# A change to a kernel

A Trainium2 kernel in raw Bass. Each change is traced through the code before it is run; then its result is given, and at the end why.

## The inputs

From the reference program:

~~~python
kernel_name = 'mk_flamingo_gated_d1_seqx_r2_1afa08'
~~~

The reference program's inputs, by name, type and shape:

~~~text
x: float32 [4, 2048, 512]
ctx_1024: float32 [4, 77, 512]
g_xattn: float32 [1]
g_ffn: float32 [1]
L0_xattn_ln_gamma: float32 [512]
L0_xattn_ln_beta: float32 [512]
L0_xattn_w_q: float32 [512, 1024]
L0_xattn_w_kv: float32 [512, 2048]
L0_xattn_w_out: float32 [1024, 512]
L0_xattn_b_out: float32 [512]
L0_xattn_gate: float32 [1]
L0_ffn_gate_w: float32 [10, 512]
L0_ffn_gate_b: float32 [10]
L0_ffn_expert_w: float32 [8, 512, 512]
L0_ffn_expert_b: float32 [8, 512]
~~~

## The kernel

This version passes the check below. Parts that the changes do not touch are left out, as marked.

~~~python
from contextlib import ExitStack
import concourse.bass as bass
from concourse import mybir
from concourse.alu_op_type import AluOpType as ALU
F32 = mybir.dt.float32
F16 = mybir.dt.float16
I32 = mybir.dt.int32
U32 = mybir.dt.uint32
ACT = mybir.ActivationFunctionType
AX_X = mybir.AxisListType.X
P = 128
D = 512
DT = D // P
HEADS = 16
DH = 64
INNER = HEADS * DH
PAIRS = INNER // P
BATCH = 4
SEQ = 2048
KEYS = 77
TOKENS = BATCH * SEQ
TILES = TOKENS // P
TPB = SEQ // P
COLS = HEADS * KEYS
KT = -(-COLS // P)
# ... lines 26 to 28 left out
BANK_HEADS = (6, 5, 5)
HEAD0 = (0, 6, 11)
PT_GROUPS = ((0, 4), (4, 8), (8, 10))
EPS = 1e-5
EXPERTS = 8
GATES = EXPERTS + 2
TOP_K = 2
# ... lines 36 to 39 left out
TABLE_ROWS = TABLE_TILES * P
# ... lines 41 to 53 left out
PRODUCTS = ((0, 0), (0, 1), (1, 0))
REGION = DT * 2 * COLS
# ... lines 56 to 58 left out
def load_u(engine, u_sb, u_dram, b, g):
# ... lines 60 to 62 left out
    yield engine.dma_start(u_sb[:, k0:whole], u[k0 * P:whole * P].rearrange("(k p) l n -> p k l n", p=P))
    if k1 == KT:
        first = (KT - 1) * P
        yield engine.dma_start(u_sb[0:LAST, KT - 1], u[first:COLS, 0:1].broadcast_to([LAST, 2, D]))
        yield engine.dma_start(u_sb[LAST:P, KT - 1, 0], u[first:first + ROOM, 1])
        yield engine.dma_start(u_sb[LAST:LAST_LO, KT - 1, 1], u[first + ROOM:COLS, 1])
class Rows:
    def __init__(self, stack, nc):
        def sb(name, shape, dt=F32):
            return stack.enter_context(nc.sbuf_tensor(name, shape, dt))
        def sem(name):
            return stack.enter_context(nc.semaphore(name))
# ... lines 75 to 84 left out
        self.z_parts = sb("z_parts", [P, 2, 2, D], F16)
        self.zT = sb("zT", [P, 2, 2, DT, P], F16)
        self.gate_parts = sb("gate_parts", [P, DT, 2, GATES], F16)
# ... lines 88 to 95 left out
        self.spread_ready = sem("spread_ready")
        self.rstd_ready = sem("rstd_ready")
        self.z_ready = sem("z_ready")
        self.affine_done = sem("affine_done")
# ... lines 100 to 108 stand in the diff
    MEASURED, NORMALIZED, SPLIT, TURNED, THIRD = 2, 5, 9, 13, 15
    C_SCALE, W16, V_SCALE = 16.0, 64.0, 16.0
    K_SCALE, WQ_SCALE = 2.0, M_SCALE * DH ** -0.5 / 2.0
    KV_CHUNKS, WQ_CHUNKS, WOUT_CHUNKS = 4, 2, 2
    PER_CHUNK = PAIRS // WOUT_CHUNKS
    PAIR_KEYS = 2 * KEYS
    TWOS = PAIRS // 2
    KD = KT // 2
    NU = BATCH * KD
    CK = BATCH * KEYS
    HALVES = (slice(0, DH), slice(DH, P))
    SEQ = [("ctx", n) for n in range(DT // 2)] + [("k", n) for n in range(TWOS)] + [("gates", 0)]
    SEQ += [("wq", n) for n in range(TWOS)]
    SEQ += [("v", n) for n in range(TWOS)] + [("m", n) for n in range(PAIRS)]
    for n in range(NU):
        SEQ += [("u", n)]
        SEQ += [("m", PAIRS + k) for k in range(n * (DT - 1) * PAIRS // NU, (n + 1) * (DT - 1) * PAIRS // NU)]
    AT = {job: n for n, job in enumerate(SEQ)}
    with ExitStack() as stack:
        def sb(name, shape, dt=F32):
            return stack.enter_context(nc.sbuf_tensor(name, shape, dt))
        def sem(name):
            return stack.enter_context(nc.semaphore(name))
        CHUNK = 2 * DT * D
# ... lines 133 to 135 left out
        def as_raw(chunk):
            return chunk.bitcast(F32).rearrange("p (t n) -> p t n", t=DT)
        def as_parts(chunk):
            return chunk.rearrange("p (l t n) -> p l t n", l=2, t=DT)
        k_parts = arena[:, 0:2 * PAIRS * CK].rearrange("p (l m c) -> p l m c", l=2, m=PAIRS)
# ... lines 141 to 144 left out
        ctxT = arena[:, at:at + 2 * DT * CK].rearrange("p (l t c) -> p l t c", l=2, t=DT)
        at = REGION // 2 + CHUNK
        fill = arena[:, at:at + 2 * FILL * 4].bitcast(F32).rearrange("p (r w) -> p r w", w=4)
        ones_row = arena[0:1, at + 2 * FILL * 4:at + 2 * FILL * 4 + KEYS]
        lent = u_sb[:].rearrange("p k l n -> p (k l n)")
        ctx_sb = lent[0:KEYS, 0:2 * BATCH * D].bitcast(F32).rearrange("p (b d) -> p b d", b=BATCH)
        raw_wout = lent[:, 0:2 * PAIRS * D].bitcast(F32).rearrange("p (m n) -> p m n", m=PAIRS)
        at = 2 * PAIRS * D
# ... lines 153 to 155 left out
        wout_parts = sb("wout_parts", [P, PAIRS, 2, D], F16)
        u_stage = sb("u_stage", [P, US, 2, 2, D], F16)
        wq_parts = sb("wq_parts", [P, 2, PAIRS, D], F16)
        bias_parts = sb("bias_parts", [1, 2, D], F16)
        gates, tanhs = row.gates, row.tanhs
        u_gain = sb("u_gain", [P, 1])
        tanh_half = sb("tanh_half", [P, 1])
        banks = [stack.enter_context(nc.psum_tensor(f"fold{i}", [P, 2, 512], F32)) for i in range(NB)]
        ident_in = sem("ident_in")
        ctx_in = sem("ctx_in")
        kv_in = [sem(f"kv_in{i}") for i in range(KV_CHUNKS)]
        wq_in = [sem(f"wq_in{i}") for i in range(WQ_CHUNKS)]
        wout_in = [sem(f"wout_in{i}") for i in range(WOUT_CHUNKS)]
        small_in = sem("small_in")
        gate_rows_in = sem("gate_rows_in")
# ... lines 171 to 181 left out
        product_ready = sem("product_ready")
        hi_ready = sem("hi_ready")
        lo_ready = sem("lo_ready")
# ... lines 185 to 192 left out
        def head_of(to, h):
            return to[:, :, h * KEYS:(h + 1) * KEYS]
        def job(what, n):
            bank = banks[AT[what, n] % NB]
            keys = bank[:, :, 0:CK]
# ... lines 198 to 202 left out
            if what == "gates":
                return [(row.gate_parts[:, :, 0, :], row.gate_parts[:, :, 1, :],
                         bank[:, 0, 0:DT * GATES].rearrange("p (t g) -> p t g", t=DT), G_SCALE)]
            if what == "wq":
                return [(wq_parts[:, 0, two], wq_parts[:, 1, two], bank[:], WQ_SCALE)]
            if what == "v":
                return [(head_of(v_block[half, 0], 4 * n + 2 * k + a), head_of(v_block[half, 1], 4 * n + 2 * k + a),
                         bank[half, k, 0:CK].rearrange("p (b j) -> p b j", b=BATCH), V_SCALE / (C_SCALE * W16))
                        for k in range(2) for a, half in enumerate(HALVES)]
            if what == "m":
                t, m = divmod(n, PAIRS)
                hi, lo = (m_all[:, :, t, part, m * PAIR_KEYS:(m + 1) * PAIR_KEYS].rearrange("p b (a j) -> p a b j", a=2)
# ... lines 215 to 217 left out
            to = u_sb[:, two] if q is None else u_stage[:, q % US]
            return [(to[:, :, 0], to[:, :, 1], bank[:], u_gain[:])]
        def u_pieces(n):
# ... lines 221 to 227 left out
            return [(stage[:, 0], u_sb[:, k]),
                    (stage[0:LAST, 1, 0:1].broadcast_to([LAST, 2, D]), u_sb[0:LAST, k + 1]),
                    (stage[0:ROOM, 1, 1], u_sb[LAST:P, k + 1, 0]),
                    (stage[ROOM:LAST, 1, 1], u_sb[LAST:LAST_LO, k + 1, 1])]
        def u_stores(slot, last):
            return 16 * sum(len(u_pieces(n)) for n in range(NU) if staged(n) in range(slot, last + 1, US))
        row.u_stores = [u_stores(s, NU) for s in range(US)]
        block = stack.enter_context(nc.Block())
        @block.sync
        def _(sp):
            def load_columns(to, src, c, signal):
                sp.dma_start(to, src[:, c * D:(c + 1) * D].rearrange("(t p) n -> p t n", p=P)).then_inc(signal, 16)
            sp.dma_start(ident[:], identity).then_inc(ident_in, 16)
# ... lines 241 to 245 left out
            sp.dma_start(gate_rows[:], gate_w).then_inc(gate_rows_in, 16)
# ... lines 247 to 251 left out
            sp.dma_start(gates[:, 2:3], g_ffn.rearrange("(a b) -> a b", a=1).broadcast_to([P, 1])).then_inc(small_in, 16)
            sp.dma_start(bias[:], b_out.rearrange("(a d) -> a d", a=1)).then_inc(small_in, 16)
            sp.wait_ge(product_ready, AT["ctx", DT // 2 - 1] + 1)
# ... lines 255 to 259 left out
            sp.dma_start(table.rearrange("(p c r) w -> p c (r w)", p=P, c=FILLS),
                         fill.rearrange("p r w -> p (r w)").unsqueeze(1).broadcast_to([P, FILLS, FILL * 4]),
                         ).then_inc(table_clear, 16)
            sp.dma_start(row.gamma[:], ln_gamma.rearrange("(a d) -> a d", a=1).broadcast_to([P, D])).then_inc(
                row.affine_in, 16)
            sp.dma_start(row.beta[:], ln_beta.rearrange("(a d) -> a d", a=1).broadcast_to([P, D])).then_inc(
                row.affine_in, 16)
            for i in range(2):
                sp.dma_start(row.x_ln[:, i, :], x_in[i * P:(i + 1) * P, :]).then_inc(row.x_ln_in[i], 16)
            for n in range(NU):
                if staged(n) is not None:
                    sp.wait_ge(hi_ready, AT["u", n] + 1)
                    sp.wait_ge(lo_ready, AT["u", n] + 1)
                if n == NORMALIZED:
                    for i in range(2):
# ... lines 275 to 284 stand in the diff
            sp.wait_ge(u_stored[0], u_stores(0, 0))
            sp.wait_ge(table_clear, 16)
        @block.tensor
        def _(pe):
            def bank(n):
                if n >= NB:
                    pe.wait_ge(hi_ready, n - NB + 1)
                    pe.wait_ge(lo_ready, n - NB + 1)
                return banks[n % NB]
            def turn_ctx(n, out):
                for t in range(2):
                    for b in range(BATCH):
                        last = pe.transpose(out[:, t, b * KEYS:(b + 1) * KEYS],
                                            ctx_sb[:, b, (2 * n + t) * P:(2 * n + t + 1) * P], ident[0:KEYS, 0:KEYS])
                return last
            def project(m, out):
                c, col = divmod(m * P, D)
                for h in range(2):
                    pe.wait_ge(kvw_hi_ready, 2 * c + h + 1)
                    pe.wait_ge(kvw_lo_ready, 2 * c + h + 1)
                    for k in range(2):
                        for t in range(2 * h, 2 * h + 2):
                            for wp, cp in PRODUCTS:
                                last = pe.matmul(out[:, k, 0:CK], kvw_parts[c][:, wp, t, col + k * P:col + (k + 1) * P],
                                                 ctxT[:, cp, t, :], start=(t == 0 and (wp, cp) == PRODUCTS[0]),
                                                 stop=(t == DT - 1 and (wp, cp) == PRODUCTS[-1]))
                return last
            def turn_gates(out):
                pe.wait_ge(gate_rows_in, 16)
                for t in range(DT):
                    last = pe.transpose(out[:, 0, t * GATES:(t + 1) * GATES], gate_rows[:, t * P:(t + 1) * P],
                                        ident[0:GATES, 0:GATES])
                return last
            def turn_wq(n, out):
                c, col = divmod(2 * n * P, D)
                pe.wait_ge(wq_in[c], 16)
                for k in range(2):
                    for t in range(DT):
                        last = pe.transpose(out[:, k, t * P:(t + 1) * P], raw_wq[c][:, t, col + k * P:col + (k + 1) * P],
                                            ident[:])
                return last
            def multiply_m(n, out):
                t, m = divmod(n, PAIRS)
                for wp, kp in PRODUCTS:
                    for a, half in enumerate(HALVES):
                        last = pe.matmul(out[:, a, 0:CK], wq_parts[half, wp, m, t * P:(t + 1) * P], k_parts[half, kp, m, :],
                                         start=((wp, kp) == PRODUCTS[0]), stop=((wp, kp) == PRODUCTS[-1]))
                return last
            def multiply_u(n, out):
# ... lines 334 to 337 left out
                for k in range(2 * j, 2 * j + 2):
# ... lines 339 to 343 left out
                    for m in range((keys - 1) // PAIR_KEYS, k * P // PAIR_KEYS - 1, -1):
                        mine = P if (m + 1) * PAIR_KEYS >= keys else (m + 1) * PAIR_KEYS - k * P
                        for vp, wp in PRODUCTS:
                            last = pe.matmul(out[0:mine, k - 2 * j, :], v_block[:, vp, b, k * P:k * P + mine],
                                             wout_parts[:, m, wp, :],
                                             start=((vp, wp) == PRODUCTS[0]), stop=((vp, wp) == PRODUCTS[-1]))
                            if k == 0 and (vp, wp) == PRODUCTS[0]:
# ... lines 351 to 356 stand in the diff
                out = bank(at)
                if what == "ctx":
                    last = turn_ctx(n, out)
                elif what == "k":
                    if n == 0:
                        pe.wait_ge(hi_ready, AT["ctx", DT // 2 - 1] + 1)
                        pe.wait_ge(lo_ready, AT["ctx", DT // 2 - 1] + 1)
# ... lines 364 to 368 left out
                elif what == "v":
                    last = project(PAIRS + 2 * n, out)
                elif what == "m":
                    if n < PAIRS:
                        pe.wait_ge(hi_ready, AT["wq", n // 2] + 1)
                        pe.wait_ge(lo_ready, AT["wq", n // 2] + 1)
                    last = multiply_m(n, out)
                else:
                    if n == 0:
                        pe.wait_ge(hi_ready, AT["v", TWOS - 1] + 1)
# ... lines 379 to 384 stand in the diff
        ORDER = [step for job_ in SEQ for step in [job_] + AFTER.get(job_, [])]
        @block.scalar
        def _(act):
            act.wait_ge(row.half_ready, 1)
            act.activation(tanh_half[:], row.minus_half[:], ACT.Tanh)
            for what, n in ORDER:
# ... lines 391 to 395 left out
                if what == "wout":
                    pairs = slice(n * PER_CHUNK, (n + 1) * PER_CHUNK)
                    act.wait_ge(wout_in[n], 16)
                    act.mul(wout_parts[:, pairs, 0, :], raw_wout[:, pairs], W16).then_inc(wout_hi_ready, 1)
# ... lines 400 to 409 left out
                if what == "u":
                    if n == 0:
                        act.wait_ge(gain_ready, 1)
                    if n == SPLIT:
                        for i in range(2):
                            act.wait_ge(row.affine_done, i + 1)
                            act.copy(row.z_parts[:, i, 0, :], row.z[:, i, :]).then_inc(row.z_hi_ready, 1)
# ... lines 417 to 419 left out
                act.wait_ge(product_ready, AT[what, n] + 1)
                for hi, lo, sums, scale in job(what, n):
                    last = act.activation(hi, sums, ACT.Copy, scale=scale)
                last.then_inc(hi_ready, 1)
        @block.vector
        def _(dve):
# ... lines 426 to 435 left out
            dve.memset(ones16[:], 1.0)
            dve.wait_ge(ident_in, 16)
            dve.tensor_copy(ident16[:], ident[:])
            for what, n in ORDER:
# ... lines 440 to 476 left out
                dve.wait_ge(hi_ready, AT[what, n] + 1)
# ... lines 478 to 482 left out
                last.then_inc(lo_ready, 1)
        @block.gpsimd
        def _(pool):
# ... lines 486 to 489 left out
            for c in range(WOUT_CHUNKS):
                pairs = slice(c * PER_CHUNK, (c + 1) * PER_CHUNK)
                pool.wait_ge(wout_hi_ready, c + 1)
                pool.tensor_scalar(raw_wout[:, pairs], raw_wout[:, pairs], W16, None, ALU.mult).then_inc(wout_scaled, 1)
                pool.wait_ge(wout_scaled, c + 1)
                pool.tensor_tensor(wout_parts[:, pairs, 1, :], raw_wout[:, pairs], wout_parts[:, pairs, 0, :],
# ... lines 496 to 500 left out
            for i in range(2):
                pool.wait_ge(row.z_hi_ready, i + 1)
                pool.tensor_tensor(row.z_parts[:, i, 1, :], row.z[:, i, :], row.z_parts[:, i, 0, :],
                                   ALU.subtract).then_inc(row.z_lo_ready, 1)
            pool.wait_ge(row.spread_ready, 3)
            pool.tensor_tensor(row.rstd[:, 0], row.spread[:, 0], row.minus_half[:], ALU.pow).then_inc(row.rstd_ready, 1)
def attend(nc, ident, ident16, x_in, u_dram, m_all, u_sb, comb, gate_b,
           ln, table, placed, ones16, expert_w, w_parts, listing, expert_b, expert_bias, bias_in):
    with ExitStack() as stack:
        def sb(name, shape, dt=F32):
            return stack.enter_context(nc.sbuf_tensor(name, shape, dt))
        def psum(name, shape, dt=F32):
            return stack.enter_context(nc.psum_tensor(name, shape, dt))
        def sem(name):
            return stack.enter_context(nc.semaphore(name))
        w_raw = sb("w_raw", [P, 2, D // 2])
        gamma, beta, x_ln, z, z_parts, zT = ln.gamma, ln.beta, ln.x_ln, ln.z, ln.z_parts, ln.zT
        stats, moments, spread, rstd, minus_half = ln.stats, ln.moments, ln.spread, ln.rstd, ln.minus_half
        gate_parts, ffn_gain = ln.gate_parts, ln.ffn_gain
        x_res = sb("x_res", [P, 2, D])
        top = sb("top", [P, 2, HEADS])
        less = sb("less", [P, 2, HEADS])
        minus_scale = sb("minus_scale", [P, BANK_HEADS[0]])
# ... lines 524 to 534 left out
        yT = sb("yT", [P, 2, 2, DT, P], F16)
# ... lines 536 to 557 left out
        row = sb("row", [P, GROUP * TOP_K])
# ... lines 559 to 561 left out
        tile_whole = sb("tile_whole", [P, GROUP * TOP_K], I32)
        tile_f = sb("tile_f", [P, GROUP * TOP_K])
        part_f = sb("part_f", [P, GROUP * TOP_K])
        kept = sb("kept", [P, GROUP, TOP_K])
# ... lines 566 to 574 stand in the diff
        totals = routing[:, RANK0 + GROUP * TOP_K * EXPERTS:RANK0 + (GROUP + 1) * TOP_K * EXPERTS]
        w_in = [sem(f"w_in{s}") for s in range(2)]
        w_hi_ready = sem("w_hi_ready")
        w_lo_ready = sem("w_lo_ready")
        u_in = [sem(f"u_in{g}") for g in range(len(PT_GROUPS))]
        x_ln_in, zT_in = ln.x_ln_in, ln.zT_in
        stats_ready, moments_ready, spread_ready, rstd_ready = (
            ln.stats_ready, ln.moments_ready, ln.spread_ready, ln.rstd_ready)
        z_ready, affine_done, z_hi_ready, z_lo_ready = ln.z_ready, ln.affine_done, ln.z_hi_ready, ln.z_lo_ready
# ... lines 584 to 590 stand in the diff
        pT_hi_in = [sem(f"pT_hi_in{s}") for s in range(2)]
        pT_lo_in = [sem(f"pT_lo_in{s}") for s in range(2)]
        inverse_ready = sem("inverse_ready")
        p_ready = sem("p_ready")
# ... lines 595 to 627 left out
        def live(i):
            return not isinstance(i, int) or 0 <= i < TILES
        def later(i, n):
            return not isinstance(i, int) or i >= n
        def live_group(g):
            return not isinstance(g, int) or 0 <= g < GROUPS
        def run(engine, step, tail):
            first, last = 3 * GROUP, TILES - GROUP
            for i in range(first):
                step(i, i % 2, i // GROUP, i % GROUP)
            with engine.Fori(0, (last - first) // GROUP) as r:
                for k in range(GROUP):
                    step(GROUP * r + first + k, k % 2, r + first // GROUP, k)
# ... lines 641 to 646 left out
        def side(g):
            return 1 if isinstance(g, int) and g == GROUPS - 2 else 0
        def landed(i, s):
            return 8 * (i - s) + 16
        def w_half(i, s, part):
            at = part * D + s * (D // 2)
            return w_parts[:, bass.ds(i // 2, 1), at:at + D // 2].rearrange("p a n -> p (a n)")
        def rows(tensor, i):
            return tensor[bass.ds(i * P, P), :]
        block = stack.enter_context(nc.Block())
        @block.sync
        def _(sp):
            def load_x_ln(i, s):
                sp.dma_start(x_ln[:, s, :], rows(x_in, i)).then_inc(x_ln_in[s], 16)
            def load_x_res(i, s):
                sp.dma_start(x_res[:, s, :], rows(x_in, i)).then_inc(x_res_in[s], 16)
            def load_w(i, s):
                if later(i, 2):
                    sp.wait_ge(w_lo_ready, i - 1)
                w_rows = expert_w.rearrange("e (t p) (h n) -> (e t) h p n", p=P, h=2)
                sp.dma_start(w_raw[:, s, :], w_rows[bass.ds(i // 2, 1), s].rearrange("a p n -> (a p) n")).then_inc(
                    w_in[s], 16)
            def turn_z(i, s):
                sp.wait_ge(z_hi_ready, i + 1)
                sp.nop(nofuse=True)
                sp.wait_ge(z_lo_ready, i + 1)
                sp.nop(nofuse=True)
                if later(i, 2):
                    sp.wait_ge(scores_ready, 3 * (i - 1))
                    sp.nop(nofuse=True)
                sp.dma_start_transpose(out=zT[:, s].rearrange("p l t q -> p (l t) q"),
                                       in_=z_parts[:, s].rearrange("p l d -> p (l d)")).then_inc(zT_in[s], 16)
# ... lines 679 to 697 left out
                sp.nop(nofuse=True)
                sp.dma_start_transpose(out=pT[:, s, 1], in_=p_parts[:, 1]).then_inc(pT_lo_in[s], 16)
            def store(i, s):
                sp.wait_ge(x_out_ready, i + 1)
# ... lines 702 to 708 stand in the diff
                if live(i - 2):
                    if later(i, 4):
                        sp.wait_ge(x_out_ready, i - 3)
                    load_x_res(i - 2, s)
# ... lines 713 to 724 left out
            def batch(b, first=False, last=False):
                i0 = b * TPB
                step(i0, 0)
                if first:
                    for u_stored, stores in zip(ln.u_stored, ln.u_stores):
# ... lines 730 to 732 left out
                if first:
                    for i in range(2, 6):
                        step(i, i % 2)
                else:
                    for g in range(len(PT_GROUPS)):
                        sp.wait_ge(u_read, 3 * i0 + g - 2)
                        sp.nop(nofuse=True)
                        for load in load_u(sp, u_sb, u_dram, b, g):
                            load.then_inc(u_in[g], 16)
                with sp.Fori(2 if first else 0, TPB // 2 - 3) as q:
# ... lines 743 to 747 left out
            batch(0, first=True)
# ... lines 749 to 754 left out
            sp.dma_start(expert_bias[:], expert_b.rearrange("(a e) d -> a e d", a=1).broadcast_to(
                [P, EXPERTS, D])).then_inc(bias_in, 16)
# ... lines 757 to 759 left out
        def _(pe):
            def score(i, s, banks):
                if 0 in banks:
                    pe.wait_ge(zT_in[s], landed(i, s))
                for k in banks:
                    if later(i, 2):
                        pe.wait_ge(exp_ready, 3 * (i - 2) + k + 1)
                    n, c0 = BANK_HEADS[k] * KEYS, HEAD0[k] * KEYS
                    for t in range(DT):
                        for zp, mp in PRODUCTS:
                            m = m_all[:, bass.ds(i // TPB, 1), t, mp, c0:c0 + n].rearrange("p a c -> p (a c)")
                            last = pe.matmul(scores[s][k][:, 0:n], zT[:, s, zp, t, :], m,
                                             start=(t == 0 and (zp, mp) == PRODUCTS[0]),
                                             stop=(t == DT - 1 and (zp, mp) == PRODUCTS[-1]))
                    last.then_inc(scores_ready, 1)
            def mix_values(i, s):
# ... lines 776 to 778 left out
                for g, (k0, k1) in enumerate(PT_GROUPS):
                    if later(i, TPB):
                        pe.wait_ge(u_in[g], (64 if k1 == KT else 16) * (i // TPB))
                    for k in range(k0, min(k1, KT - 1)):
                        for pp, up in PRODUCTS:
                            last = pe.matmul(mix[:], pT[:, s, pp, k, :], u_sb[:, k, up, :],
                                             start=(k == 0 and (pp, up) == PRODUCTS[0]), stop=False)
                    if k1 == KT:
                        for part, n in ((0, P), (1, LAST_LO)):
                            last = pe.matmul(mix[:], pT[0:n, s, part, KT - 1, :], u_sb[0:n, KT - 1, part, :],
# ... lines 789 to 792 left out
            def turn_last(i, s):
                pe.wait_ge(y_ready, i + 1)
                pe.wait_ge(exp_ready, 3 * TILES)
                for t in range(DT):
                    last = pe.transpose(turned[:, t, :], y[:, s, t * P:(t + 1) * P], ident[:])
                last.then_inc(y_turned, 1)
            def gate(i, s, q, turn):
                if isinstance(i, int) and i == TILES - 1:
# ... lines 801 to 808 left out
                bank = gate_bank[:, turn].rearrange("p l g -> p (l g)")
                for t in range(DT):
                    pe.matmul(bank, yT[:, s, 0, t, :], gate_parts[:, t].rearrange("p l g -> p (l g)"), start=(t == 0),
                              stop=False)
                    last = pe.matmul(bank[:, 0:GATES], yT[:, s, 1, t, :], gate_parts[:, t, 0, :], start=False,
                                     stop=(t == DT - 1))
                last.then_inc(gate_summed, 1)
            def rank(g):
# ... lines 817 to 821 left out
                pe.matmul(rank_bank, ones16[:], placed[:].unsqueeze(1).broadcast_to([P, GROUP, TOP_K * EXPERTS]),
                          start=False, stop=False)
                for t in range(GROUP - 1):
                    last = pe.matmul(rank_bank[:, t + 1:], ones16[:], onehot[:, t:t + 1].broadcast_to(
# ... lines 826 to 837 stand in the diff
                    gate(i - 4, s, q, turn)
            def tail(i, s, turn):
                if live(i - 2):
                    mix_values(i - 2, s)
# ... lines 842 to 848 left out
                if i == TILES + GROUP - 1:
                    rank(GROUPS - 1)
                    pe.wait_ge(placed_ready, GROUPS + 1)
                    pe.matmul(totals, ones16[:], placed[:], start=True, stop=True).then_inc(counted, 1)
            run(pe, step, tail)
        @block.scalar
        def _(act):
            def split_z(i, s):
                act.wait_ge(affine_done, i + 1)
                if later(i, 2):
                    act.wait_ge(zT_in[s], landed(i - 2, s))
                    act.nop(nofuse=True)
                act.copy(z_parts[:, s, 0, :], z[:, s, :]).then_inc(z_hi_ready, 1)
            def exponent(i, s, k):
# ... lines 863 to 865 left out
                for h in range(HEAD0[k], HEAD0[k] + BANK_HEADS[k]):
                    at = (h - HEAD0[k]) * KEYS
                    last = act.activation(expd[:, s, h * KEYS:(h + 1) * KEYS], scores[s][k][:, at:at + KEYS], ACT.Exp,
# ... lines 869 to 890 left out
                act.activation(w_half(i, s, 0), w_raw[:, s, :], ACT.Copy, scale=W_SCALE).then_inc(w_hi_ready, 1)
            def exponent_gap(g):
                act.wait_ge(gap_ready, g + 1)
                act.activation(ratio[:], gap[:], ACT.Exp).then_inc(ratio_ready, 1)
# ... lines 895 to 903 stand in the diff
                if live(i - 3):
                    split_y(i - 3, 1 - s)
                if live(i):
                    exponent(i, s, 2)
# ... lines 908 to 924 left out
            act.wait_ge(bias_in, 16)
            act.mul(expert_bias[:], expert_bias[:], W_SCALE)
        @block.vector
        def _(dve):
# ... lines 929 to 936 left out
            def normalize(i, s):
                if later(i, 2):
                    dve.wait_ge(z_lo_ready, i - 1)
# ... lines 940 to 946 left out
            def less_top(i, s, k):
                h0, nh = HEAD0[k], BANK_HEADS[k]
                bank = scores[s][k][:, 0:nh * KEYS].rearrange("p (h j) -> p h j", h=nh)
                dve.wait_ge(scores_ready, 3 * i + k + 1)
                dve.tensor_reduce(top[:, s, h0:h0 + nh], bank, AX_X, ALU.max).then_inc(top_ready, 1)
# ... lines 952 to 954 left out
            def probabilities(i, s):
# ... lines 956 to 959 left out
                dve.scalar_tensor_tensor(e, e, P_SCALE, inverse[:, s].unsqueeze(2).broadcast_to([P, HEADS, KEYS]),
# ... lines 961 to 1075 left out
            def place_3(g):
                if later(g, 1) and side(g) == 0:
                    dve.wait_ge(listing.scattered[0], 16 * GROUP * TOP_K * (g - side(g - 1)))
# ... lines 1079 to 1101 left out
            def place_6(g):
                after(g, 11)
                dve.tensor_tensor(placed[:], placed[:], hot_sum[:], ALU.add).then_inc(placed_ready, 1)
# ... lines 1105 to 1263 left out
            dve.memset(placed[:], 0.0).then_inc(placed_ready, 1)
# ... lines 1265 to 1268 left out
            listing.find_tiles(dve, 0).then_inc(listing.listed, 1)
        @block.gpsimd
        def _(pool):
# ... lines 1272 to 1274 left out
            def z_low(i, s):
                pool.wait_ge(z_hi_ready, i + 1)
                pool.tensor_tensor(z_parts[:, s, 1, :], z[:, s, :], z_parts[:, s, 0, :], ALU.subtract).then_inc(
# ... lines 1278 to 1338 left out
class Listing:
    def __init__(self, stack, nc):
        def sb(name, shape, dt=F32):
            return stack.enter_context(nc.sbuf_tensor(name, shape, dt))
# ... lines 1343 to 1358 left out
        self.scattered = [stack.enter_context(nc.semaphore(f"scattered{n}")) for n in range(3)]
        self.done = stack.enter_context(nc.semaphore("list_done"))
        self.listed = stack.enter_context(nc.semaphore("listed"))
        self.steps = 0
    def scatter(self, pool, table, side, t, k, signal):
        pool.indirect_dma_start(table, bass.IndirectOffsetOnAxis(
# ... lines 1365 to 1374 left out
        last, n = self.tiles_f, 1
# ... lines 1376 to 1396 left out
class Choice:
    def __init__(self, stack, nc, k, x_got, sum_got, yT_banks, out_banks):
        def sem(name):
            return stack.enter_context(nc.semaphore(f"{name}_{k}"))
        def sb(name, shape, dt):
            return stack.enter_context(nc.sbuf_tensor(f"{name}_{k}", shape, dt))
# ... lines 1403 to 1406 left out
        self.yT_bank, self.out_bank = yT_banks, out_banks
# ... lines 1408 to 1410 left out
        self.y_hi_ready = sem("y_hi_ready")
        self.y_lo_ready = sem("y_lo_ready")
        self.yT_summed = sem("yT_summed")
        self.expert_summed = sem("expert_summed")
        self.biased_ready = sem("biased_ready")
        self.result_ready = sem("result_ready")
        self.put = [sem(f"put{s}") for s in range(RING)]
def run_experts(nc, ident, ones16, w_parts, slots, expert_bias, bias_in, got_rings, comb, x_final, table, listing):
    R = RING
    EARLY = 4
    LEAD = 4
    TURNS = 3
    with ExitStack() as stack:
        def sb(name, shape, dt=F32):
            return stack.enter_context(nc.sbuf_tensor(name, shape, dt))
        y = sb("expert_y", [P, TURNS, D], F32)
        biased = sb("biased", [P, TURNS, D], F32)
        result = sb("result", [P, R, D], F32)
        yT = sb("expert_yT", [P, TURNS, 2, DT, P], F16)
        w_of = w_parts.rearrange("p (e t) x -> p e t x", t=DT)
        yT_banks = [stack.enter_context(nc.psum_tensor(f"yT_bank{s}", [P, DT, P], F32)) for s in range(TURNS)]
        out_banks = [stack.enter_context(nc.psum_tensor(f"out_bank{s}", [P, D], F32)) for s in range(TURNS)]
        one_ring, two_ring = got_rings
        choices = [Choice(stack, nc, 0, one_ring, one_ring, yT_banks, out_banks),
                   Choice(stack, nc, 1, two_ring[:, :, 0], two_ring[:, :, 1], yT_banks, out_banks)]
        early_x = sb("early_x", [P, EARLY, 1], I32)
        early_sum = sb("early_sum", [P, EARLY, 1], I32)
        early_ready = stack.enter_context(nc.semaphore("early_ready"))
        early_sum_in = [stack.enter_context(nc.semaphore(f"early_sum_in{s}")) for s in range(EARLY)]
        halves = comb.rearrange("n (l d) -> (n l) d", l=2)
        tile_expert, inner_passes = listing.tile_expert, listing.inner_passes
        cleared = stack.enter_context(nc.semaphore("cleared"))
        spare_bank = stack.enter_context(nc.psum_tensor("spare_bank", [P, D], F32))
        warmed = stack.enter_context(nc.semaphore("warmed"))
        WARM = 14
        entry_in = [stack.enter_context(nc.semaphore(f"entry_in{n}")) for n in range(2)]
        FIRST = 2
        def entries(k, r):
            if k == 0:
                return entry_in[0], 16 * (FIRST + R * r)
# ... lines 1451 to 1454 left out
        def later(j, n):
            return not isinstance(j, int) or j >= n
        def first_pass(r):
            return isinstance(r, int) and r == 0
        def buffer(s):
            return s % R % TURNS
# ... lines 1461 to 1464 left out
        def run(engine, c, step, lead, uses_experts=False):
# ... lines 1466 to 1481 left out
        block = stack.enter_context(nc.Block())
        @block.sync
        def _(sp):
            spots = table.rearrange("(p t) w -> p t w", p=P)
            def fetch(k, r, places, signals):
                for s, (place, signal) in enumerate(zip(places, signals)):
                    sp.dma_start(slots[:, k, r * R + s, :],
                                 spots[:, bass.ds(place, 1), :].rearrange("p a w -> p (a w)")).then_inc(signal, 16)
            def places(k, r):
                row = listing.tile_at[0:1, k, r * R:(r + 1) * R]
                return nc.values_load_multi_w_load_instructions(row, (sp.engine,), min_val=0, max_val=TABLE_TILES - 1,
                                                                skip_runtime_bounds_check_because="find_tiles clamps it")[1]
            sp.wait_ge(listing.listed, 1)
            first = places(0, 0)
            sp.wait_ge(listing.scattered[0], 16 * TOP_K * (TILES - 2 * GROUP))
            sp.wait_ge(listing.scattered[1], 16 * 2 * GROUP)
            fetch(0, 0, first, FIRST * entry_in[0:1] + (R - FIRST) * entry_in[1:2])
            for r in range(1, PASSES):
                sp.wait_ge(entry_in[0], 16 * (FIRST + R * (r - 1)))
                fetch(0, r, places(0, r), R * entry_in[0:1])
                if r == 1:
                    sp.wait_ge(listing.listed, 2)
                    sp.wait_ge(listing.scattered[2], 16 * 2 * GROUP)
# ... lines 1505 to 1511 left out
        def _(pool):
            def gather(signal, to, source, rows):
                pool.indirect_dma_start(to, None, source, bass.IndirectOffsetOnAxis(ap=rows, axis=0),
                                        bounds_check=source.shape[0] - 1, oob_is_err=False).then_inc(signal, 16)
# ... lines 1516 to 1541 left out
            for c in choices:
                def step(r, s, live, _):
                    if live(LEAD) and not (c.k == 0 and first_pass(r) and s + LEAD < LEAD):
                        _, place, j = at(r, s, LEAD)
                        gathers(c, place, j)
                    if live(-1):
                        _, place, j = at(r, s, -1)
# ... lines 1549 to 1558 left out
        def _(pe):
# ... lines 1560 to 1584 left out
            for c in choices:
# ... lines 1586 to 1590 left out
                if c.k == 1:
                    pe.wait_ge(listing.listed, 2)
                tiles = run(pe, c, step, 1, uses_experts=True)
        @block.scalar
        def _(act):
            def high_y(c, j, s):
# ... lines 1597 to 1599 left out
                act.copy(yT[:, s, 0], c.yT_bank[s][:]).then_inc(c.y_hi_ready, 1)
# ... lines 1601 to 1608 left out
            def clear(ring, n):
                act.activation(ring, ones16[:, 0:1].broadcast_to([P, n]), ACT.Copy, scale=0.0).then_inc(cleared, 1)
# ... lines 1611 to 1625 left out
        def _(dve):
# ... lines 1627 to 1638 left out
            def low_y(c, j, s):
# ... lines 1640 to 1642 left out
                dve.tensor_tensor(yT[:, s, 1], c.yT_bank[s][:], yT[:, s, 0], ALU.subtract).then_inc(c.y_lo_ready, 1)
            def weigh_bias(c, r, s, j, e):
# ... lines 1645 to 1650 left out
                dve.scalar_tensor_tensor(biased[:, buffer(s), :],
                                         expert_bias[:, bass.ds(e, 1), :].rearrange("p a n -> p (a n)"), own[:, 1:2],
                                         c.sum_got[:, s, :], ALU.mult, ALU.add).then_inc(c.biased_ready, 1)
            def name_out(c, r, s, j, first_tiles):
# ... lines 1655 to 1660 left out
                own = slots[:, c.k, bass.ds(j, 1), 0:1].rearrange("p a b -> p (a b)")
# ... lines 1662 to 1666 left out
            def finish(c, r, s, j):
                own = slots[:, c.k, bass.ds(j, 1), 1:2].rearrange("p a b -> p (a b)")
# ... lines 1669 to 1671 left out
                dve.scalar_tensor_tensor(result[:, s, :], c.out_bank[buffer(s)][:], own, biased[:, buffer(s), :],
# ... lines 1673 to 1677 left out
            listing.find_tiles(dve, 1).then_inc(listing.listed, 1)
# ... lines 1679 to 1700 left out
def flamingo_block(nc, x, ctx_1024, g_xattn, g_ffn, L0_xattn_ln_gamma, L0_xattn_ln_beta, L0_xattn_w_q,
                   L0_xattn_w_kv, L0_xattn_w_out, L0_xattn_b_out, L0_xattn_gate, L0_ffn_gate_w, L0_ffn_gate_b,
                   L0_ffn_expert_w, L0_ffn_expert_b, identity, out):
    x_in = x.rearrange("b s d -> (b s) d")
    x_final = out.rearrange("b s d -> (b s) d")
    u_dram = nc.dram_tensor("u_dram", [BATCH, COLS, 2, D], F16, kind="Internal").ap()
    comb = nc.dram_tensor("comb", [TOKENS, 2 * D], F32, kind="Internal").ap()
    table = nc.dram_tensor("table", [TABLE_ROWS, 4], F32, kind="Internal").ap()
    with ExitStack() as stack:
        ident = stack.enter_context(nc.sbuf_tensor("ident", [P, P], F32))
        ident16 = stack.enter_context(nc.sbuf_tensor("ident16", [P, P], F16))
        ones16 = stack.enter_context(nc.sbuf_tensor("ones16", [P, P], F16))
        placed = stack.enter_context(nc.sbuf_tensor("placed", [P, TOP_K * EXPERTS], F16))
        arena = stack.enter_context(nc.sbuf_tensor("arena", [P, REGIONS * REGION], F16))
        m_all = arena[:, REGION:].rearrange("p (b t l c) -> p b t l c", b=BATCH, t=DT, l=2)
        w_parts = arena[:, 0:EXPERTS * DT * W_STEP].rearrange("p (e x) -> p e x", x=W_STEP)
        u_sb = stack.enter_context(nc.sbuf_tensor("u_sb", [P, KT, 2, D], F16))
        row = Rows(stack, nc)
        fold_context(nc, ident, identity, ident16, ones16, L0_xattn_w_q, L0_xattn_w_kv, L0_xattn_w_out, L0_xattn_b_out, L0_xattn_gate,
                     g_xattn, ctx_1024, arena, m_all, u_dram, u_sb, table,
                     x_in, L0_xattn_ln_gamma, L0_xattn_ln_beta, L0_ffn_gate_w, g_ffn, row)
        listing = Listing(stack, nc)
        bias_in = stack.enter_context(nc.semaphore("bias_in"))
        expert_bias = u_sb[:].rearrange("p k l n -> p (k l n)")[:, 0:2 * EXPERTS * D].bitcast(F32).rearrange(
            "p (e n) -> p e n", e=EXPERTS)
        attend(nc, ident, ident16, x_in, u_dram, m_all, u_sb, comb,
               L0_ffn_gate_b, row, table, placed, ones16, L0_ffn_expert_w, w_parts, listing, L0_ffn_expert_b, expert_bias,
               bias_in)
        slots = stack.enter_context(nc.sbuf_tensor("slots", [P, TOP_K, LIST, 4], F32))
        got_rings = [stack.enter_context(nc.sbuf_tensor("one_ring", [P, RING, D], F32)),
                     stack.enter_context(nc.sbuf_tensor("two_ring", [P, RING, 2, D], F32))]
        run_experts(nc, ident, ones16, w_parts, slots, expert_bias, bias_in, got_rings, comb, x_final, table, listing)
_INS = ['x', 'ctx_1024', 'g_xattn', 'g_ffn', 'L0_xattn_ln_gamma', 'L0_xattn_ln_beta', 'L0_xattn_w_q',
        'L0_xattn_w_kv', 'L0_xattn_w_out', 'L0_xattn_b_out', 'L0_xattn_gate', 'L0_ffn_gate_w', 'L0_ffn_gate_b',
        'L0_ffn_expert_w', 'L0_ffn_expert_b']
def kernel(**inputs):
    import numpy as _np
    import concourse.bacc as _bacc
    from concourse import mybir as _mybir
# ... lines 1740 to 1744 left out
    for name, a in given:
        arrays[f"in_{name}_dram"] = a
        args.append(nc.dram_tensor(f"in_{name}_dram", a.shape, _mybir.dt.from_np(a.dtype), kind="ExternalInput").ap())
# ... lines 1748 to 1751 left out
~~~

## The check

Each version is built for the chip and then run in the instruction-level simulator with its race detector on. The run must end, and the outputs must be finite and agree with the reference within bounds. A version can fail by a data race, a semaphore race, a deadlock, NaN or inf, wrong values, a read of memory that it has not written, or a refusal by the build. The simulator fills memory that was never written with NaN and refuses most reads of bytes that still belong to an earlier tile.

## Change 1, to the kernel above

~~~diff
--- before.py
+++ after.py
@@ -100,9 +100,11 @@
         self.z_hi_ready = sem("z_hi_ready")
         self.z_lo_ready = sem("z_lo_ready")
         self.zT_in = [sem(f"zT_in{s}") for s in range(2)]
+        self.scores_ready = sem("scores_ready")
 def fold_context(nc, ident, identity, ident16, ones16, wq, wkv, wout, b_out, gate, g_xattn, ctx, arena, m_all, u_dram,
                  u_sb, table, x_in, ln_gamma, ln_beta, gate_w, g_ffn, row):
     NB = 4
+    SCORE_PAIR = 3
     US = FOLD_SLOTS
     FILL = 66
     FILLS = TABLE_TILES // FILL
@@ -275,10 +277,12 @@
                         sp.wait_ge(row.z_ready, i + 1)
                         sp.dma_start(row.x_ln[:, i, :], x_in[(i + 2) * P:(i + 3) * P, :]).then_inc(row.x_ln_in[i], 16)
                 if n == TURNED:
-                    sp.wait_ge(row.z_hi_ready, 1)
-                    sp.wait_ge(row.z_lo_ready, 1)
-                    sp.dma_start_transpose(out=row.zT[:, 0].rearrange("p l t q -> p (l t) q"),
-                                           in_=row.z_parts[:, 0].rearrange("p l d -> p (l d)")).then_inc(row.zT_in[0], 16)
+                    for i in range(2):
+                        sp.wait_ge(row.z_hi_ready, i + 1)
+                        sp.wait_ge(row.z_lo_ready, i + 1)
+                        sp.dma_start_transpose(out=row.zT[:, i].rearrange("p l t q -> p (l t) q"),
+                                               in_=row.z_parts[:, i].rearrange("p l d -> p (l d)")).then_inc(
+                                                   row.zT_in[i], 16)
                 if staged(n) is not None:
                     for piece, to in u_pieces(n):
                         sp.dma_start(to, piece).then_inc(u_stored[staged(n) % US], 16)
@@ -351,6 +355,18 @@
                                 for part in range(2):
                                     pe.matmul(out[0:KEYS, 0, :], ones_row, bias_parts[:, part], start=False, stop=False)
                 return last
+            def first_scores(k):
+                pair = -(-(HEAD0[k] + BANK_HEADS[k]) // 2)
+                need = max(AT["m", (DT - 1) * PAIRS + pair - 1] + 1, len(SEQ) - 1 - (len(SEQ) - 1 - SCORE_PAIR) % NB)
+                pe.wait_ge(hi_ready, need)
+                pe.wait_ge(lo_ready, need)
+                n, c0 = BANK_HEADS[k] * KEYS, HEAD0[k] * KEYS
+                for t in range(DT):
+                    for zp, mp in PRODUCTS:
+                        last = pe.matmul(banks[SCORE_PAIR][:, k, 0:n], row.zT[:, 0, zp, t, :], m_all[:, 0, t, mp, c0:c0 + n],
+                                         start=(t == 0 and (zp, mp) == PRODUCTS[0]),
+                                         stop=(t == DT - 1 and (zp, mp) == PRODUCTS[-1]))
+                last.then_inc(row.scores_ready, 1)
             pe.wait_ge(ident_in, 16)
             pe.wait_ge(ctx_in, 16)
             for at, (what, n) in enumerate(SEQ):
@@ -379,6 +395,9 @@
                         pe.wait_ge(lo_ready, AT["v", TWOS - 1] + 1)
                     last = multiply_u(n, out)
                 last.then_inc(product_ready, 1)
+            pe.wait_ge(row.zT_in[0], 16)
+            for k in range(2):
+                first_scores(k)
         AFTER = {("ctx", DT // 2 - 1): [("kvw", 0), ("kvw", 1), ("kvw", 2), ("kvw", 3)], ("k", 2): [("kvw", 4), ("kvw", 5)],
                  ("wq", 1): [("kvw", 6), ("kvw", 7)], ("wq", 3): [("wout", 0)], ("v", 0): [("gains", 0)],
                  ("v", 1): [("wout", 1)]}
@@ -566,9 +585,10 @@
         kept_sum = sb("kept_sum", [P, GROUP])
         kept_div = sb("kept_div", [P, GROUP])
         kept_inv = sb("kept_inv", [P, GROUP])
-        scores = [[psum(f"scores{s}_{k}", [P, 512]) for k in range(3)] for s in range(2)]
+        scores = [[None, None, psum("scores0_2", [P, 512])], [psum(f"scores1_{k}", [P, 512]) for k in range(3)]]
         mix = psum("mix", [P, D])
         routing = psum("routing", [P, 512])
+        scores[0][0:2] = [psum(f"scores0_{k}", [P, 512]) for k in range(2)]
         gate_bank = routing[:, 0:RANK0].rearrange("p (t l g) -> p t l g", t=GROUP, l=2)
         turned = scores[0][0][:].rearrange("p (t q) -> p t q", t=DT)
         rank_bank = routing[:, RANK0:RANK0 + GROUP * TOP_K * EXPERTS].rearrange("p (t e) -> p t e", t=GROUP)
@@ -584,7 +604,7 @@
         x_res_in = [sem(f"x_res_in{s}") for s in range(2)]
         stored = [sem(f"stored{s}") for s in range(2)]
         const_ready = sem("const_ready")
-        scores_ready = sem("scores_ready")
+        scores_ready = ln.scores_ready
         top_ready = sem("top_ready")
         less_ready = sem("less_ready")
         exp_ready = sem("exp_ready")
@@ -702,7 +722,7 @@
                 sp.dma_start(rows(comb, i).rearrange("q (l d) -> q l d", l=2),
                              x_out[:, s, :].unsqueeze(1).broadcast_to([P, 2, D])).then_inc(stored[s], 16)
             def step(i, s):
-                if live(i + 1):
+                if live(i + 1) and not (isinstance(i, int) and i == 0):
                     turn_z(i + 1, 1 - s)
                 if live(i - 4) and not (isinstance(i, int) and i - 4 == TILES - 1):
                     turn_y(i - 4, s)
@@ -826,12 +846,13 @@
                         [P, GROUP - 1 - t, TOP_K * EXPERTS]), start=False, stop=(t == GROUP - 2))
                 last.then_inc(rank_summed, 1)
             def step(i, s, q, turn):
-                if live(i):
+                first = isinstance(i, int) and i == 0
+                if live(i) and not first:
                     score(i, s, (0,))
                 if turn == 2 and live_group(q - 2):
                     rank(q - 2)
                 if live(i):
-                    score(i, s, (1, 2))
+                    score(i, s, (2,) if first else (1, 2))
                 if live(i - 2):
                     mix_values(i - 2, s)
                 if live(i - 4):
@@ -895,9 +916,12 @@
             def step(i, s, q, turn):
                 if live(i - 1):
                     split_p(i - 1, 1 - s)
+                first = isinstance(i, int) and i == 0
+                if first:
+                    split_z(i + 2, s)
                 if live(i):
                     exponent(i, s, 0)
-                if live(i + 2):
+                if live(i + 2) and not first:
                     split_z(i + 2, s)
                 if live(i):
                     exponent(i, s, 1)
~~~

### Trace

1. The diff, hunk by hunk.
 - Rows and fold_context: `row.scores_ready` is created in `Rows`, and `SCORE_PAIR = 3` names `banks[3]`, the fourth two-bank PSUM tensor.
 - SP at `n == TURNED`: both z tiles are transposed (`zT[:, 0]`, `zT[:, 1]`), signalling `zT_in[0]` and `zT_in[1]`.
 - PE: new `first_scores(k)` writes `banks[3][:, k, 0:n]` from `row.zT[:, 0]` and `m_all[:, 0]`, after waits on `hi_ready` and `lo_ready` at `need`. It is called for k = 0, 1 after the SEQ loop.
 - attend, PSUM: allocation order becomes scores0_2, scores1_0..2, mix, routing, scores0_0, scores0_1.
 - attend, `scores_ready`: now the shared semaphore.
 - SP `step`: no `turn_z(1)` at i = 0.
 - PE `step`: tile 0 scores bank 2 only.
 - ACT `step`: `split_z(2)` moves ahead of `exponent(0, s, 0)`.

2. PSUM placement. Four fold tensors of [P, 2, 512] fp32 take 2 banks each, so all 8. In attend there are 3 + 3 + 2 = 8 one-bank tensors. Allocated in ascending order, scores0_2 is bank 0, scores1 is 1 to 3, mix 4, routing 5, scores0_0 6 and scores0_1 7. `banks[3]` is banks 6 and 7, so the halves match. The two sets fit, and `turned` still aliases `scores[0][0]`, defined after that slot is filled.

3. SP transposes. z_parts rows 0 and 1 come from `act.copy(row.z_parts[:, i, 0, :]...)` at SPLIT = 9 and the Pool subtraction. The new loop waits `z_hi_ready` and `z_lo_ready` at i + 1. Both DMAs are issued from SP, which the Trainium skill treats as one transposing stream, so no second stream is in flight with them. In attend, `score(1, 1, ...)` waits `landed(1, 1)` = 8·0 + 16 = 16 on `zT_in[1]`, reached by the fold DMA. The next `turn_z` is i = 2, at step 1, and it waits `scores_ready` 3, which tile 0 reaches with 2 increments in the fold and 1 in attend. The counts balance.

4. ACT hoist. Could `split_z(2, 0)` ahead of `exponent(0, 0, 0)` block? It waits `affine_done` 3 and `zT_in[0]` at `landed(0, 0)` = 16; the latter is already reached. `normalize(2)` waits `z_lo_ready` 1, already made in the fold. DVE's step order is left out. Previously only `exponent(0, s, 0)` stood before this split, and the printed `less_top` waits only on `scores_ready`. No cycle is visible in the printed lines.

5. Length of SEQ, needed for `need`. DT = 4, PAIRS = 8, TWOS = 4, COLS = 1232, KT = 10, KD = 5, NU = 20. Before the u loop: 2 ctx + 4 k + 1 gates + 4 wq + 4 v + 8 m = 23 jobs. The loop adds 20 u and 24 m. The total is 67, with indices 0 to 66.

6. The tail of SEQ. For u n, the following m jobs have k in range(n·24//20, (n+1)·24//20).
 - n = 15: range(18, 19), so m 26 at index 23 + 16 + 18 = 57.
 - n = 18: range(21, 22), so m 29 at index 23 + 19 + 21 = 63.
 - n = 19: u 19 at index 64, then range(22, 24), so m 30 at 65 and m 31 at 66.
 Job 63 uses `banks[63 % 4]` = `banks[3]`; 64, 65 and 66 use banks 0, 1 and 2. The last user of `banks[3]` before the scores is therefore m 29, which writes `out[:, a, 0:CK]` (308 columns) in both halves.

7. `need` for each k. The second term is 66 − (66 − 3) % 4 = 66 − 3 = 63.
 - k = 0: pair = 3, first term AT["m", 26] + 1 = 58, so need = max(58, 63) = 63.
 - k = 1: heads end at 11, pair = 6, first term AT["m", 29] + 1 = 64, so need = 64.
 `hi_ready` rises once per job, so job index 63 is evacuated only when it reaches 64. The second term is the index of the last user, not its count. For k = 1 the first term happens to supply 64; for k = 0 nothing does.

8. Does another wait supply 64 before `first_scores(0)`? `bank(n)` waits n − NB + 1: job 64 waits 61, job 65 waits 62, job 66 waits 63. The m branch waits only when n < PAIRS, not for 30 or 31. `pe.wait_ge(row.zT_in[0], 16)` follows SP's work at u 13 (index 23 + 13 + 15 = 51) and ACT's split at u 9, both well before job 63. Some waits inside `multiply_u` are left out, but that code belongs to job 64 and its printed operands are `v_block`, `wout_parts` and the bias row, none of them made by job 63. So PE knows only that jobs 0 to 62 are evacuated.

9. The collision. ACT, after `act.wait_ge(product_ready, 64)`, reads m 29's sums from `banks[3]`; DVE then waits `hi_ready` 64 and makes the lo half (its lines are left out; `lo_ready` 64 follows it). `first_scores(0)` meanwhile may write `banks[3][:, 0, 0:462]` with start set, over the 308 columns of half a = 0. PE queue order orders its own writes only. The page on PSUM states that a TensorE write and a ScalarE or VectorE access to one bank × quadrant at once raise a collision, and that PSUM must be guarded by semaphore. Jobs 64 to 66 put distance in time between the two, but no ordering edge.

10. Remaining operand check. `first_scores(0)` reads columns 0 to 461, pairs 0 to 2, up to m 26 at index 57, covered by 63. k = 1 reads up to pair 5, covered by 64. The 462 and 385 fp32 columns fit one bank. In attend, `exponent(0)` and `less_top` wait on the shared `scores_ready`, whose sole incrementer is PE. No fault there.

11. Weighing. The count for k = 0 is one short: 63 where 64 is needed. It leaves ACT's read of job 63 in `banks[3]` (with DVE's lo pass behind it) unordered with PE's score matmuls, on every schedule as an absent edge. Wrong `m_all` values for pair 5 would follow only if the timing actually overlapped. A race detector should report the unordered PSUM access first; the chance of passing rests on its noticing only accesses that overlap in time.

Verdict before the run: it fails with a data race (chance of passing: 8 in 100).

### Result

The version failed with a data race.

~~~text
PsumBankConflict: PSUM bank conflict (core 0): PE WRITE(fold3) and the earlier Activation READ(fold3) both use PSUM bank 6, partitions 0-31, and nothing orders them: the earlier instruction is Activation instruction #91 and engine PE is only synchronized with Activation instructions through #90.
Prior Instruction I-1212 : ACT Activation wait:S[product_ready]>=64 out=[dt.float16@arena_set+18018:[[49280, 128], [77, 2], [9856, 4], [1, 77]]] in=[dt.float32@fold3_set:[[1024, 128], [512, 2], [1, 308]], 0, 1, 0] func=ActivationFunctionType.Copy  update:S[hi_ready]++1
Current Instruction I-1002 :  PE Matmult wait:S[lo_ready]>=63 out=[dt.float32@fold3_set:[[1024, 128], [1, 462]]] in=[dt.float16@arena_set+9856:[[49280, 128], [1, 462]], dt.float16@zT_set:[[2048, 128], [1, 128]]] start_tensor_calc=True stop_tensor_calc=False tile_size=(128, 128) tile_position=(0, 0) 
~~~

## Trying a fix

Step 7 found it: the matmul waiting `lo_ready` >= 63 with 462 columns is `first_scores(0)`; the Activation read behind `product_ready` >= 64 is job 63, m 29, in bank 6. The second term of `need` must be a count, 64, not an index.

~~~diff
--- before.py
+++ after.py
@@ -358,5 +358,5 @@
             def first_scores(k):
                 pair = -(-(HEAD0[k] + BANK_HEADS[k]) // 2)
-                need = max(AT["m", (DT - 1) * PAIRS + pair - 1] + 1, len(SEQ) - 1 - (len(SEQ) - 1 - SCORE_PAIR) % NB)
+                need = max(AT["m", (DT - 1) * PAIRS + pair - 1] + 1, len(SEQ) - (len(SEQ) - 1 - SCORE_PAIR) % NB)
                 pe.wait_ge(hi_ready, need)
                 pe.wait_ge(lo_ready, need)
~~~

The second term becomes 67 - 3 = 64, so both calls wait until ACT and DVE have finished job 63, the last user of `banks[3]`. Both semaphores reach 67 without needing the scores, so no deadlock follows. What remains is a second fault behind the first: the scores carried into attend through banks 6 and 7, or the hoisted `split_z` against left-out waits. The printed counts balance, so passing is likely. Chance of passing: 87 in 100.

The patched version read memory that it had not written, or went out of bounds.

~~~text
RuntimeError: Attempt to read data for psum tensor scores0_0 (id: 11) accessed memory that's potentially conflicting with
  - fold3 (line 165, 
~~~

### A second try, on top of the first

The `PsumBankConflict` is gone; a second fault that it hid now shows. The message, cut after "(line 165, ", says that a read of `scores0_0` meets bytes of `fold3`. The change writes tile 0's scores through `banks[SCORE_PAIR]`, a tensor of fold_context's stack, and lets attend allocate `scores0_0` and `scores0_1` at the same banks 6 and 7. Tile 0 then skips `score(i, s, (0,))` and bank 1, so `less_top` reads tensors that nothing wrote under their own names. The address matches, the ownership does not; both tensors have this slip. One tensor has to live through both phases. It must also be released before run_experts, whose printed 3 + 3 + 1 banks leave only one of the eight.

~~~diff
--- before.py
+++ after.py
@@ -163,5 +163,5 @@
         u_gain = sb("u_gain", [P, 1])
         tanh_half = sb("tanh_half", [P, 1])
-        banks = [stack.enter_context(nc.psum_tensor(f"fold{i}", [P, 2, 512], F32)) for i in range(NB)]
+        banks = [stack.enter_context(nc.psum_tensor(f"fold{i}", [P, 2, 512], F32)) for i in range(SCORE_PAIR)] + [row.pair]
         ident_in = sem("ident_in")
         ctx_in = sem("ctx_in")
@@ -586,8 +586,8 @@
         kept_div = sb("kept_div", [P, GROUP])
         kept_inv = sb("kept_inv", [P, GROUP])
-        scores = [[None, None, psum("scores0_2", [P, 512])], [psum(f"scores1_{k}", [P, 512]) for k in range(3)]]
+        scores = [[ln.pair[:, 0, :], ln.pair[:, 1, :], psum("scores0_2", [P, 512])],
+                  [psum(f"scores1_{k}", [P, 512]) for k in range(3)]]
         mix = psum("mix", [P, D])
         routing = psum("routing", [P, 512])
-        scores[0][0:2] = [psum(f"scores0_{k}", [P, 512]) for k in range(2)]
         gate_bank = routing[:, 0:RANK0].rearrange("p (t l g) -> p t l g", t=GROUP, l=2)
         turned = scores[0][0][:].rearrange("p (t q) -> p t q", t=DT)
@@ -1741,4 +1741,6 @@
         u_sb = stack.enter_context(nc.sbuf_tensor("u_sb", [P, KT, 2, D], F16))
         row = Rows(stack, nc)
+        shared = stack.enter_context(ExitStack())
+        row.pair = shared.enter_context(nc.psum_tensor("score_pair", [P, 2, 512], F32))
         fold_context(nc, ident, identity, ident16, ones16, L0_xattn_w_q, L0_xattn_w_kv, L0_xattn_w_out, L0_xattn_b_out, L0_xattn_gate,
                      g_xattn, ctx_1024, arena, m_all, u_dram, u_sb, table,
@@ -1751,4 +1753,5 @@
                L0_ffn_gate_b, row, table, placed, ones16, L0_ffn_expert_w, w_parts, listing, L0_ffn_expert_b, expert_bias,
                bias_in)
+        shared.close()
         slots = stack.enter_context(nc.sbuf_tensor("slots", [P, TOP_K, LIST, 4], F32))
         got_rings = [stack.enter_context(nc.sbuf_tensor("one_ring", [P, RING, D], F32)),
~~~

The fold writes and attend reads the same `score_pair`, so ownership no longer changes between them. Banks total 2 + 3·2 = 8 in the fold and 2 + 6 = 8 in attend, and `shared.close()` frees the pair for run_experts. The risks are the allocator's view of a PSUM release while later SBUF tensors are open, a left-out use that needs a tensor instead of a view, and a left-out wait against the hoisted split. Passing is likely. Chance of passing: 82 in 100.

The patched version passed the check.

The run confirms that the patched version passes in the simulator; it was not run on a chip. The patch cures both faults: `need` asks for 64 at k = 0, and one tensor spans both phases. The wait is raised only to the count that the last user of `banks[3]` needs, and no part of the change is given up. The first patch supplies order that was missing in the program. The second changes which tensor owns the bytes: if the addresses match as step 2 has them, the same scores are written and read, and no run shows that the second fault would give wrong values on a chip. The second try says "`less_top` reads tensors that nothing wrote under their own names"; the message names `scores0_0` but no reading instruction, so `less_top` is likely, not shown.

## Why change 1 failed

The rule for the first fault is the Trainium skill's PSUM page: a TensorE write and a ScalarE access to one bank and quadrant at once raise an error and spoil data, so a semaphore has to order them. Before the change there was no `first_scores`, and `bank(n)` waited n − NB + 1, the right count.

The rule for the second fault is the check's own: most reads of bytes that still belong to an earlier tensor are refused, even where the address is right. Before the change, PE wrote all of tile 0's scores inside attend, into the tensors that attend then read. Correcting the wait alone therefore could not pass.

On a chip, results can be wrong whenever the two overlap; how often they would was not measured.

The trace in hindsight. The forecast before the run was right. Step 7 decided it, and step 8 closed the other routes. A recount gives the same job indices and needs. Step 2 checked that the bank addresses match and stopped there: it did not ask which tensor owns the bytes that attend reads, and so missed the second fault. Its ascending order is borne out for fold3, whose first half is bank 6, and the refusal of `scores0_0` over fold3's bytes agrees with it in attend. The patched version no longer depends on that order. Step 4 rests on DVE's left-out order; the pass shows no deadlock there. Step 10 says that `exponent(0)` waits on `scores_ready`, but the lines of `exponent` that hold its waits are left out, so that part is unsupported. Its "No fault there" also passes over the ownership of the scores. Step 11's doubt is settled: the checker reported the absent order. Its "only if the timing actually overlapped" is too narrow: scores written wholly before ACT or DVE reads m 29's sums would spoil them too.

To carry over. When a new writer reuses a ring buffer after its loop, check that each call is ordered after the buffer's last user. With a count that rises once per job, a wait does this from that user's index plus one upward. Check it separately for each call, since another term of a max may cover only some calls. When data then crosses into a later phase, this check needs, for most reads, one tensor to hold it in both; for those, that two tensors share an address is not enough.
